# A change to a kernel

A Trainium2 kernel in raw Bass. Each change is traced through the code before it is run; then its result is given, and at the end why.

## The inputs

The reference program's inputs, by name, type and shape:

~~~text
x: float32 [2, 1024, 256]
ctx_1024: float32 [2, 77, 256]
mask_BxS2_ik0: int32 [2, 77]
g_xattn: float32 [1]
g_ffn: float32 [1]
L0_xattn_q_w: float32 [256, 256]
L0_xattn_q_b: float32 [256]
L0_xattn_k_w: float32 [256, 256]
L0_xattn_k_b: float32 [256]
L0_xattn_v_w: float32 [256, 256]
L0_xattn_v_b: float32 [256]
L0_ffn_gate_w: float32 [256, 8]
L0_ffn_w1: float32 [8, 256, 1024]
L0_ffn_w2: float32 [8, 1024, 256]
~~~

## The kernel

This version passes the check below. Parts that the changes do not touch are left out, as marked.

~~~python
from contextlib import ExitStack
import concourse.bass as bass
from concourse import mybir
F32 = mybir.dt.float32
F16 = mybir.dt.float16
BF16 = mybir.dt.bfloat16
I32 = mybir.dt.int32
ACT = mybir.ActivationFunctionType
ALU = mybir.AluOpType
AX = mybir.AxisListType
P = 128
MB = 128
EPS = 1e-5
WSCALE = 256.0
QSCALE = 16.0
MASKED = -1.0e30
UNROLL = 4
def at(t, n=1):
    return bass.ds(t, n)
def flamingo_moe_block(nc, x, ctxT, mask, g_xattn, g_ffn, wqT, q_b, wkT, k_b, wvT, v_b, gate_w, w1, w2, out):
    B, L, D = x.shape
    LK = mask.shape[1]
    H, HD = 16, D // 16
    E, _, F = w1.shape
    NT = B * L // P
    TB = L // P
    KD = D // P
    KF = F // P
    HG = P // HD
    NG = H // HG
    RG = 4
    PW = 2 * LK
    SW = 2 * PW
    HR = H // RG
    HK = H * LK
    NC = -(-HK // P)
    TAIL = HK - (NC - 1) * P
    VW = HD + 1
    CH = 3
    head0 = [min(P * c // LK, H - CH) for c in range(NC)]
    NP = B * L * 2 // (2 * MB)
    NU = 2 * NP + E - 1
    NJ = NP + E - 1
    units = [[2 * i, 2 * i + 1] if i < NP else [NP + i] for i in range(NJ)]
    first_unit = [u[0] for u in units] + [NU]
    first_step = [KF * MB // 512 * u for u in first_unit]
    sent = [MB // P * sum(len(units[n]) for n in range(i % 2, i + 1, 2)) * 16 for i in range(NJ)]
    RW = 2 * D + 2 + 2 * E
    TOK = slice(2 * D, 2 * D + 2)
    WTS = slice(2 * D + 2, RW)
    NS = 4
    CAP = B * L + MB
    DUMP = (E - 1) * CAP + B * L
    GT = UNROLL
    CONSTS = 11
    POOL_LOW = (1,)
    WCH = 4 * E
    LG = SW
    xs = nc.dram_tensor("token_rows", [E * CAP, RW // 2], I32).ap()
    with ExitStack() as ctx:
        def sb(name, shape, dt):
            return ctx.enter_context(nc.sbuf_tensor(name, shape, dt))
        def ps(name, shape, dt=F32):
            return ctx.enter_context(nc.psum_tensor(name, shape, dt))
        def sem(name):
            return ctx.enter_context(nc.semaphore(name))
        X = sb("X", [P, NT, D], F32)
        W = sb("W", [P, WCH + 2, 2, F], F16)
        Wf = W[:, :, :, :].rearrange("p n s f -> p (n s f)").bitcast(F32).rearrange("p (n f) -> p n f", f=F)
        We = W[:, 0:WCH, :, :].rearrange("p (e c) s f -> p e c s f", c=4)
        kbd = sb("kbd", [P, B, NG, 2, PW], F16)
        vbd = sb("vbd", [P, B, NC, CH * VW], F32)
        prob = sb("prob", [P, 2, HK], F32)
        probT = sb("probT", [P, NC * P], F32)
        rows = sb("rows", [P, GT, RW], F16)
        xn = sb("xn", [P, 2, D], F32)
        xnT = sb("xnT", [P, 2, 2, KD, P], F16)
        qT = sb("qT", [P, 2, 2, NG, P], F16)
        att = sb("att", [P, D], F32)
        xn2 = sb("xn2", [P, GT, D], F32)
        xn2T = sb("xn2T", [P, 2, D], F32)
        wqs = sb("wqs", [P, 2, KD, D], F16)
        lent = {"probT": [probT[:, :], 0],
                "prob": [prob[:, :, :].rearrange("p a b -> p (a b)"), 0]}
        def setup_view(n, where="probT"):
            room, o = lent[where]
            lent[where][1] = o + n
            assert o + n <= room.shape[1]
            return room[:, o:o + n]
# ... lines 90 to 99 left out
        spare = Wf[:, WCH:WCH + 2, :].rearrange("p n f -> p (n f)")
# ... lines 101 to 105 left out
        owner = setup_view(NU * E, "spare").rearrange("p (j e) -> p j e", j=NU)
        ownerS = setup_view(E * E, "spare").rearrange("p (j e) -> p j e", j=E)
        rowP = setup_view(NU * E, "spare")[0:1, :].rearrange("p (j e) -> p j e", j=NU)
        rowS = setup_view(E * E, "spare")[0:1, :].rearrange("p (j e) -> p j e", j=E)
        named = setup_view(NU * E, "spare")[0:1, :].rearrange("p (j e) -> p j e", j=NU)
        zrows = setup_view(RW // 2, "spare").bitcast(F16)
        weighed = xn[:, :, :].rearrange("p a d -> p (a d)")[:, 0:NU * E].rearrange("p (j e) -> p j e", j=NU)
        upto = setup_view(E * E, "spare").rearrange("p (e k) -> p e k", e=E)
        uexp, urow, srow = (probT[0:1, GT * RW // 2 + o:GT * RW // 2 + o + n]
                            for o, n in ((0, NU), (NU, NU), (2 * NU, E)))
        hid = lent["prob"][0][:, 0:NS * 512].rearrange("p (q n) -> p q n", q=NS)
        hidS = sb("hidS", [P, NS, 2, 512], F16)
        xb = rows[:, 0:4, :].rearrange("p (a h) d -> p a h d", a=2)
        xbT = probT[:, 0:4 * D].bitcast(F16).rearrange("p (a n) -> p a n", a=2)
        rows_late = probT[:, 0:GT * RW // 2].bitcast(F16).rearrange("p (t d) -> p t d", t=GT)
        yb = xn2[:, 0:4, :].rearrange("p (a h) d -> p a h d", a=2)
        gate = sb("gate", [P, KD, E], F32)
        ident = sb("ident", [P, P], F32)
        wscale = sb("wscale", [P, 1], F32)
        ident16 = sb("ident16", [P, P], F16)
        before = sb("before", [P, P], BF16)
# ... lines 127 to 133 left out
        kb = sb("kb", [P, NG], F32)
        gains = sb("gains", [P, 4], F32)
        gffn = sb("gffn", [P, 1], F32)
        iota_i = xn2[:, :, :].rearrange("p a d -> p (a d)")[:, 0:2 * NU].bitcast(I32).rearrange("p (s j) -> p s j", s=2)
        stat1 = xn2T[:, :, :].rearrange("p a d -> p (a d)")[:, 0:NT * 6].rearrange("p (t s) -> p t s", t=NT)
        mv1 = sb("mv1", [P, NT, 2], F32)
        ve1 = sb("ve1", [P, NT], F32)
        rstd1 = sb("rstd1", [P, NT], F32)
        neghalf = sb("neghalf", [P, NT], F32)
        held = sb("held", [P, 1], F32)
# ... lines 144 to 146 left out
        mv2 = sb("mv2", [P, 2, 2], F32)
        ve2 = sb("ve2", [P, 2, 1], F32)
# ... lines 149 to 157 left out
        slot = sb("slot", [P, 2, GT], F32)
        tokens = sb("tokens", [P, NT], I32)
        blk_tok = sb("blk_tok", [P, NU], I32)
        blk_w = sb("blk_w", [P, NU], F32)
        sloti_late = sb("sloti_late", [P, 2, GT], I32)
        sloti = sb("sloti", [P, 2, GT], I32)
        count = sb("count", [P, E], F32)
        desc = sb("desc", [P, E], F32)
        eoff = sb("eoff", [P, E], F32)
# ... lines 167 to 179 left out
        pT = ps("pT", [P, 512])
# ... lines 181 to 188 left out
        tbank = [pT[:, :], pO[:, :]]
# ... lines 190 to 196 left out
        const_made = sem("const_made")
# ... lines 198 to 233 left out
        o_ps = sem("o_ps")
# ... lines 235 to 238 left out
        mv2_done = sem("mv2_done")
        ve2_done = sem("ve2_done")
        rstd2_done = sem("rstd2_done")
        xn2_ready = sem("xn2_ready")
        row_hi = sem("row_hi")
        row_lo = sem("row_lo")
        xn2T_ps = sem("xn2T_ps")
        xn2T_sb = sem("xn2T_sb")
        logit_ps = sem("logit_ps")
        logit_sb = sem("logit_sb")
        w_hi = sem("w_hi")
        w_scaled = sem("w_scaled")
        w_lo = sem("w_lo")
# ... lines 252 to 256 left out
        slots_ready = sem("slots_ready")
        rows_sent = [sem(f"rows_sent{i}") for i in range(GT)]
        zero_made = sem("zero_made")
        dump_sent = sem("dump_sent")
# ... lines 261 to 263 left out
        xbT_ps = sem("xbT_ps")
        xbT_sb = sem("xbT_sb")
        h_ps = sem("h_ps")
# ... lines 267 to 273 left out
        row_meta = sem("row_meta")
        meta_done = sem("meta_done")
# ... lines 276 to 279 left out
        def some(count):
            return not isinstance(count, int) or count > 0
        def attention_steps(eng, step):
            for s in range(NT + 2 * UNROLL):
                step(s, s % UNROLL, s // UNROLL - 2 if s > 2 * UNROLL and s % UNROLL > 0 else None)
        def live(t):
            return not isinstance(t, int) or 0 <= t < NT
        def late(t):
            return isinstance(t, int) and t >= NT - GT
        def batch_of(eng, t):
            return t // TB if isinstance(t, int) else eng.snap(t // TB)
# ... lines 291 to 305 left out
            def load_expert(e):
                if some(e * 16):
                    sp.wait_ge(w_in[0], e * 16)
                sp.dma_start(Wf[:, at(e * 4 + 2, 2), :], w1r[:, at(e), :, :].rearrange("p o k f -> p (o k) f")
                             ).then_inc(w_in[0], 16)
                if some(e * 16):
                    sp.wait_ge(w_in[1], e * 16)
                sp.dma_start(Wf[:, at(e * 4 + 4, 2), :].rearrange("p c (f d) -> p c f d", d=D),
                             w2r[:, at(e), :, :, :].rearrange("p o c f d -> p (o c) f d")).then_inc(w_in[1], 16)
# ... lines 315 to 342 left out
        def _(pool):
# ... lines 344 to 390 left out
            def inverse_deviation(c):
                q = slice(c * NT // 4, (c + 1) * NT // 4)
                pool.wait_ge(mv1_done, (c + 1) * NT // 4)
                pool.tensor_scalar(ve1[:, q], mv1[:, q, 1], EPS, None, ALU.add).then_inc(ve1_done, 1)
                pool.wait_ge(ve1_done, c + 1)
                pool.tensor_tensor(rstd1[:, q], ve1[:, q], neghalf[:, q], ALU.pow).then_inc(rstd1_done, 1)
# ... lines 397 to 405 left out
            def stand_in_rows():
                pool.wait_ge(w_lo, WCH)
                pool.memset(zrows, 0.0).then_inc(zero_made, 1)
                pool.memset(upto[:, :, :], 1.0).then_inc(zero_made, 1)
                pool.wait_ge(zero_made, 2)
                pool.affine_select(out=upto[:, :, :], in_=upto[:, :, :], compare_op=ALU.is_ge, fill=0.0, base=0,
                                   pattern=[[1, E], [-1, E]], channel_multiplier=0).then_inc(zero_made, 1)
                pool.iota(zrows[:, TOK].bitcast(I32), pattern=[[0, 1]], base=B * L, channel_multiplier=1).then_inc(zero_made, 1)
                pool.wait_ge(zero_made, 4)
                pool.dma_start(xs[DUMP:DUMP + MB, :], zrows.bitcast(I32)).then_inc(dump_sent, 16)
                pool.dma_start(out[B * L:B * L + P, :], zrows[:, 0:2 * D].bitcast(F32)).then_inc(dump_sent, 16)
            def scatter(k, slots, rows):
                for c in range(2):
                    pool.indirect_dma_start(
                        out=xs[:, :], out_offset=bass.IndirectOffsetOnAxis(ap=slots[:, c, k:k + 1], axis=0),
                        in_=rows[:, k, :].bitcast(I32), in_offset=None).then_inc(rows_sent[k], 16)
            def step(s, u, grp):
                last = isinstance(grp, int) and grp == NT // GT - 1
                group = (sloti_late, rows_late) if last else (sloti, rows)
                if isinstance(s, int) and s == NT + 2:
                    stand_in_rows()
                if grp is not None and u == 3:
                    t0 = s - (2 * UNROLL + 3)
                    pool.wait_ge(row_lo, t0 + GT)
                    pool.wait_ge(slots_ready, grp + 1)
                    pool.wait_ge(row_meta, grp * 2 + 2)
                    pool.tensor_tensor(held[:, :], neghalf[:, 0:1], neghalf[:, 0:1], ALU.mult)
                    scatter(0, *group)
                    scatter(1, *group)
                t = s
                if live(t):
                    n = pool.snap(t + 1)
                    pool.wait_ge(const_made, CONSTS)
                    pool.wait_ge(w_scaled, n)
                    for c in (1, 0) if u in POOL_LOW else (1,):
                        pool.tensor_tensor(W[:, at(t * 2 + c), 1, :].rearrange("p o f -> p (o f)"),
                                           Wf[:, at(t * 2 + c + 2), :].rearrange("p o f -> p (o f)"),
                                           W[:, at(t * 2 + c), 0, :].rearrange("p o f -> p (o f)"),
                                           ALU.subtract).then_inc(w_lo, 1)
                if isinstance(s, int) and s == 1:
                    for c in range(1, 4):
                        inverse_deviation(c)
                t, a = s - 3, (u + 1) % 2
                if live(t):
                    pool.wait_ge(ve2_done, t + 1)
                    if some(t - 1):
                        pool.wait_ge(xn2_ready, t - 1)
                    pool.tensor_tensor(rstd2[:, a, :], ve2[:, a, :], neghalf[:, 0:1], ALU.pow).then_inc(rstd2_done, 1)
                t, r = s - 7, (u + 1) % GT
                if live(t) and not late(t):
                    pool.wait_ge(row_hi, t + 1)
                    pool.tensor_tensor(rows[:, r, D:2 * D], xn2[:, r, :], rows[:, r, 0:D],
                                       ALU.subtract).then_inc(row_lo, 1)
                if isinstance(s, int) and s == NT + 2 * UNROLL - 2:
                    for t in range(NT - GT, NT):
                        pool.wait_ge(row_hi, t + 1)
                        pool.tensor_tensor(rows_late[:, t % GT, D:2 * D], xn2[:, t % GT, :], rows_late[:, t % GT, 0:D],
                                           ALU.subtract).then_inc(row_lo, 1)
                if grp is not None and u == 3:
                    scatter(2, *group)
                    scatter(3, *group)
            attention_steps(pool, step)
            pool.wait_ge(x1_sent, 16 * NT)
            pool.wait_ge(dump_sent, 32)
            for i in range(NJ):
                pool.wait_ge(meta_done, 3 * (i + 1))
                if i > 0:
                    pool.wait_ge(y_out[(i - 1) % 2], sent[i - 1])
# ... lines 474 to 479 left out
        def _(act):
# ... lines 481 to 499 left out
            def step(s, u, grp):
                def probabilities_out(t, r):
                    act.wait_ge(pt_ps, t * 3 + r + 1)
                    if r == 0:
                        if some(t):
                            act.wait_ge(o_ps, t)
                    lo_c, hi_c = 4 * r, min(4 * r + 4, NC)
                    full = hi_c if hi_c < NC else NC - 1
                    last = act.activation(probT[:, lo_c * P:full * P], pP[:, r % 2, 0:(full - lo_c) * P], ACT.Copy)
                    if hi_c == NC:
                        last = act.activation(probT[0:TAIL, full * P:NC * P],
                                              pP[0:TAIL, r % 2, (full - lo_c) * P:(NC - lo_c) * P], ACT.Copy)
                    last.then_inc(pt_sb, 1)
                def weight_high(c):
                    act.activation(W[:, at(s * 2 + c), 0, :].rearrange("p o f -> p (o f)"),
                                   Wf[:, at(s * 2 + c + 2), :].rearrange("p o f -> p (o f)"),
                                   ACT.Copy, scale=WSCALE).then_inc(w_hi, 1)
# ... lines 517 to 558 left out
                if live(s):
                    n = act.snap(s * 2 + 2)
                    act.wait_ge(const_made, CONSTS)
                    act.wait_ge(w_hi, n)
                    for c in (1, 0) if u in POOL_LOW else (1,):
                        last = act.activation(Wf[:, at(s * 2 + c + 2), :].rearrange("p o f -> p (o f)"),
                                              Wf[:, at(s * 2 + c + 2), :].rearrange("p o f -> p (o f)"),
                                              ACT.Copy, scale=WSCALE)
                    last.then_inc(w_scaled, 1)
                t, r = s - 7, (u + 1) % GT
                if live(t) and not late(t):
                    if some((t - r) * 8):
                        act.wait_ge(rows_sent[r], (t - r) * 8)
                    act.wait_ge(xn2_ready, t + 1)
                    act.activation(rows[:, r, 0:D], xn2[:, r, :], ACT.Copy).then_inc(row_hi, 1)
                if isinstance(s, int) and s == NT + 2 * UNROLL - 2:
                    for t in range(NT - GT, NT):
                        act.wait_ge(o_ps, NT)
                        act.wait_ge(xn2_ready, t + 1)
                        act.activation(rows_late[:, t % GT, 0:D], xn2[:, t % GT, :], ACT.Copy).then_inc(row_hi, 1)
            attention_steps(act, step)
            def gelu(i):
                for n in range(first_step[i], first_step[i + 1]):
                    act.wait_ge(h_ps, n + 1)
                    if n + 1 > NS:
                        act.wait_ge(h_lo, n + 1 - NS)
                    act.activation(hid[:, n % NS, :], hbank[n % NS][:, 0:512], ACT.Gelu_apprx_tanh,
                                   scale=1.0 / WSCALE).then_inc(h_act, 1)
            def y_copy(i):
                act.wait_ge(h_used, first_step[i + 1])
                act.wait_ge(meta_done, 3 * (i + 1))
                if i > 1:
                    act.wait_ge(y_out[i % 2], sent[i - 2])
                for h, n in enumerate(units[i]):
                    act.activation(yb[:, i % 2, h, :], ybank[i % 2][:, h * D:(h + 1) * D], ACT.Copy,
                                   scale=blk_w[:, n:n + 1]).then_inc(y_sb, 1)
            gelu(0)
            for i in range(1, NJ):
                gelu(i)
                y_copy(i - 1)
            y_copy(NJ - 1)
        @block.tensor
        def _(pe):
            pe.wait_ge(kv_in, 64)
            for g in range(NG):
                for k in range(KD):
                    mm = pe.matmul(pK[:, g * B * LK:(g + 1) * B * LK], wk[:, k, g * P:(g + 1) * P], cT[:, k, :],
                                   start=(k == 0), stop=(k == KD - 1))
            mm.then_inc(k_ps, 1)
            for b in range(B):
                for k in range(KD):
# ... lines 610 to 626 left out
            def step(s, u, grp):
                tp, ap = s - 3, (u + 1) % 2
                def probabilities(r):
                    if some(tp * 3 + max(r - 1, 0)):
                        pe.wait_ge(pt_sb, tp * 3 + max(r - 1, 0))
                    for c in range(4 * r, min(4 * r + 4, NC)):
                        n = P if c < NC - 1 else TAIL
                        mm = pe.transpose(pP[0:n, r % 2, (c - 4 * r) * P:(c - 4 * r + 1) * P],
                                          prob[:, ap, c * P:c * P + n], ident[:, :])
                    mm.then_inc(pt_ps, 1)
                def values(r):
                    pe.wait_ge(pt_sb, tp * 3 + r + 1)
                    for c in range(4 * r, min(4 * r + 4, NC)):
                        n = P if c < NC - 1 else TAIL
                        mm = pe.matmul(pO[:, head0[c] * VW:(head0[c] + CH) * VW], probT[0:n, c * P:(c + 1) * P],
                                       vbd[0:n, at(b), c, :].rearrange("p o n -> p (o n)"),
                                       start=(c == 0), stop=(c == NC - 1), skip_group_check=True)
                    return mm
# ... lines 645 to 648 left out
                    pe.wait_ge(prob_ready, tp + 1)
                    probabilities(0)
                    probabilities(1)
                t, r = s - 5, (u - 5) % GT
                if live(t):
                    pe.wait_ge(xn2_ready, t + 1)
                    pe.wait_ge(xnT_lo, min(s, NT) if isinstance(s, int) else s)
                    if some(NG * min(s, NT) if isinstance(s, int) else NG * s):
                        pe.wait_ge(q_lo, NG * min(s, NT) if isinstance(s, int) else NG * s)
                    for k in range(KD):
                        mm = pe.transpose(pT[:, k * P:(k + 1) * P], xn2[:, r, k * P:(k + 1) * P], ident[:, :])
                    mm.then_inc(xn2T_ps, 1)
                if live(tp):
                    if some(tp):
# ... lines 663 to 713 left out
                if live(t):
# ... lines 715 to 725 left out
                    for qs, ks in ((0, 0), (0, 1), (1, 0)):
                        for g in range(NG):
                            for r in range(RG):
                                mm = pe.matmul(pS[:, r, g * PW:(g + 1) * PW], qT[r * 32:(r + 1) * 32, a, qs, g, :],
                                               kbd[r * 32:(r + 1) * 32, at(b), g, ks, :].rearrange("p o n -> p (o n)"),
                                               start=False, stop=(qs == 1 and g == NG - 1))
                    mm.then_inc(s_ps, 1)
            attention_steps(pe, step)
            pe.wait_ge(blk_ready, 3)
            pe.wait_ge(w_lo, WCH)
            ereg = pe.alloc_register("block_expert")
            def load_x(i):
                w = len(units[i]) * P
                pe.wait_ge(xb_in[i % 2], sent[i])
                if i > 1:
                    pe.wait_ge(xbT_sb, i - 1)
                for h in range(len(units[i])):
                    for n in range(2 * KD):
                        mm = pe.transpose(tbank[i % 2].bitcast(F16)[:, n * w + h * P:n * w + (h + 1) * P],
                                          xb[:, i % 2, h, n * P:(n + 1) * P], ident16[:, :])
                mm.then_inc(xbT_ps, 1)
            def expert_of(i):
                pe.reg_load(ereg, blk_e[0:1, i:i + 1])
                return pe.snap(ereg, min_val=0, max_val=E - 1)
            def up(i):
# ... lines 751 to 753 left out
                xT = xbT[:, i % 2, 0:2 * KD * w].rearrange("p (s k n) -> p s k n", s=2, k=KD)
                pe.wait_ge(xbT_sb, i + 1)
                for s in range(first_step[i], first_step[i + 1]):
                    if s + 1 > NS:
# ... lines 758 to 796 left out
        def _(dve):
            def statistics(c):
                dve.wait_ge(x_in[c], 16)
                for t in range(c * NT // 4, (c + 1) * NT // 4):
                    dve.bn_stats(stat1[:, t, :], X[:, t, :]).then_inc(stat1_done, 1)
                for t in range(c * NT // 4, (c + 1) * NT // 4):
                    dve.wait_ge(stat1_done, t + 1)
                    dve.bn_aggr(mv1[:, t, :], stat1[:, t, :]).then_inc(mv1_done, 1)
# ... lines 805 to 821 left out
            SELECT = 20
            def wide(v):
                return v.rearrange("p (t o) -> p t o", o=1).broadcast_to([P, GT, E])
            def shift_logits(g, t0):
                dve.wait_ge(logit_sb, t0 + GT)
                lg = logit[:, at(t0, GT), :]
                dve.tensor_reduce(rv["max"][:, :], lg, AX.X, ALU.max).then_inc(route_done, 1)
                dve.wait_ge(route_done, g * 26 + 1)
                dve.tensor_tensor(rt["shift"][:, :, :], lg, wide(rv["max"][:, :]), ALU.subtract).then_inc(route_done, 1)
            def select_experts(g, t0):
                R, V = rt, rv
                base = g * 26
                n = 2
                def done(ins):
                    nonlocal n
                    n += 1
                    ins.then_inc(route_done, 1)
                def after():
                    dve.wait_ge(route_done, base + n)
# ... lines 841 to 883 left out
                dve.tensor_tensor(R["w1"][:, :, :], oh1, wide(comb[:, 0, :]), ALU.mult).then_inc(share_done, 1)
                dve.tensor_tensor(R["w2"][:, :, :], oh2, wide(comb[:, 1, :]), ALU.mult).then_inc(share_done, 1)
            def give_slots(g, t0):
                R = rt
# ... lines 888 to 891 left out
                def done(ins):
                    nonlocal n
                    n += 1
                    ins.then_inc(route_done, 1)
                def after():
                    dve.wait_ge(route_done, base + n)
# ... lines 898 to 908 left out
                after()
                done(dve.tensor_reduce(slot[:, 0, :], R["s1"][:, :, :], AX.X, ALU.add))
                done(dve.tensor_reduce(slot[:, 1, :], R["s2"][:, :, :], AX.X, ALU.add))
                last = isinstance(g, int) and g == NT // GT - 1
                rec = rows_late if last else rows
                dve.wait_ge(row_hi, t0 + GT)
                dve.wait_ge(share_done, g * 2 + 2)
                dve.wait_ge(tokens_made, 1)
                dve.tensor_copy(rec[:, :, TOK].bitcast(I32), tokens[:, at(t0, GT)].rearrange("p (t o) -> p t o", o=1)).then_inc(row_meta, 1)
                dve.tensor_tensor(rec[:, :, WTS].bitcast(F32), R["w1"][:, :, :], R["w2"][:, :, :], ALU.add).then_inc(row_meta, 1)
                after()
                dve.tensor_scalar((sloti_late if last else sloti)[:, :, :], slot[:, :, :], 0.0, None, ALU.add).then_inc(slots_ready, 1)
                assert n == 26, n
            def normalise(t, a):
                if some(t - 1):
                    dve.wait_ge(xnT_ps, t - 1)
                dve.tensor_scalar(xn[:, a, :], X[:, at(t), :].rearrange("p o d -> p (o d)"),
                                  mv1[:, at(t), 0], rstd1[:, at(t)], ALU.subtract,
                                  ALU.mult).then_inc(xn_ready, 1)
            def block_diagonal_keys():
                dve.wait_ge(kT_lo, 1)
                dve.wait_ge(pair_made, 1)
                for g in range(NG):
                    for h in range(2):
                        dve.tensor_tensor(
                            kbd[:, 0, g, h, :].rearrange("p (j k) -> p j k", j=2),
                            kTs[:, h, g, 0:LK].rearrange("p (o k) -> p o k", o=1).broadcast_to([P, 2, LK]),
                            pairm[:, :, :].broadcast_to([P, 2, LK]), ALU.mult).then_inc(kbd_done, 1)
                dve.wait_ge(mask_in, 16)
                dve.tensor_scalar(maskrow[:, :, 0, :], maski[:, :, :],
                                  0.0, MASKED, ALU.is_gt, ALU.mult).then_inc(mask_done, 1)
            def block_diagonal_values():
                dve.wait_ge(vc_ps, 1)
                dve.wait_ge(chunk_made, -(-(LK + P) // LK) + 2 * NC + 10)
                for b in range(B):
                    for n in range(2):
                        hc = NC // 2
                        src = pP[:, n, 0:hc * B * CH * VW].rearrange("p (c b h w) -> p b c h w", b=B, c=hc, h=CH)
                        dve.tensor_tensor(vbd[:, b, n * hc:(n + 1) * hc, :].rearrange("p c (h w) -> p c h w", h=CH),
                                          src[:, b, :, :, :],
                                          chunkm[:, n * hc:(n + 1) * hc, :].rearrange("p c (h o) -> p c h o", o=1).broadcast_to(
                                              [P, hc, CH, VW]), ALU.mult).then_inc(vbd_done, 1)
            def step(s, u, grp):
# ... lines 952 to 966 left out
                if live(t):
# ... lines 968 to 975 left out
                    def shift(r0):
                        dve.tensor_tensor(shifted[:, r0:r0 + 2, :, :], scores[:, r0:r0 + 2, :, :],
                                          peak[:, r0:r0 + 2, :].rearrange("p r (h o) -> p r h o", o=1).broadcast_to([P, 2, HR, LK]),
                                          ALU.subtract).then_inc(shift_done, 1)
                    shift(0)
                t, a = s, u % 2
                if live(t):
                    dve.wait_ge(xnT_hi, t + 1)
                    dve.tensor_tensor(xnT[:, a, 1, :, :], pT[:, 0:KD * P].rearrange("p (k n) -> p k n", k=KD),
                                      xnT[:, a, 0, :, :], ALU.subtract).then_inc(xnT_lo, 1)
                t, a = s - 2, u % 2
                if live(t):
                    shift(2)
                t, a, r = s - 4, u % 2, u % GT
                if live(t):
                    dve.wait_ge(rstd2_done, t + 1)
                    if some(t - GT + 1):
                        dve.wait_ge(xn2T_ps, t - GT + 1)
                        dve.wait_ge(row_lo, t - GT + 1)
                    dve.tensor_scalar(xn2[:, r, :], X[:, at(t), :].rearrange("p o d -> p (o d)"), mv2[:, a, 0:1],
                                      rstd2[:, a, :], ALU.subtract, ALU.mult).then_inc(xn2_ready, 1)
                t, a = s - 3, (u + 1) % 2
                if live(t):
                    dve.wait_ge(o_ps, t + 1)
                    heads = pO[:, 0:H * VW].rearrange("p (h w) -> p h w", h=H)
                    dve.reciprocal(rsum[:, a, :], heads[:, :, HD]).then_inc(rsum_done, 1)
# ... lines 1002 to 1010 left out
                    n = dve.snap(t + 1)
                    dve.wait_ge(const_made, CONSTS)
                    dve.wait_ge(x1_done, n)
                    dve.bn_stats(stat2[:, a, :], xt).then_inc(stat2_done, 1)
                    n = dve.snap(t + 1)
                    dve.wait_ge(const_made, CONSTS)
                    dve.wait_ge(stat2_done, n)
                    dve.bn_aggr(mv2[:, a, :], stat2[:, a, :]).then_inc(mv2_done, 1)
                    dve.wait_ge(mv2_done, t + 1)
                    dve.tensor_scalar(ve2[:, a, :], mv2[:, a, 1:2], EPS, None, ALU.add).then_inc(ve2_done, 1)
                t = s
                if live(t) and u not in POOL_LOW:
                    dve.wait_ge(w_hi, t * 2 + 2)
                    dve.scalar_tensor_tensor(out=W[:, at(t * 2), 1, :].rearrange("p o f -> p (o f)"),
                                             in0=Wf[:, at(t * 2 + 2), :].rearrange("p o f -> p (o f)"), scalar=WSCALE,
                                             in1=W[:, at(t * 2), 0, :].rearrange("p o f -> p (o f)"),
                                             op0=ALU.mult, op1=ALU.subtract).then_inc(w_lo, 1)
                if isinstance(s, int) and s == 0:
                    block_diagonal_keys()
# ... lines 1030 to 1046 left out
            def fin(ins, n=1):
                nonlocal nfin
                nfin += n
                ins.then_inc(final_done, 1)
                dve.wait_ge(final_done, nfin)
            def blkdone(ins):
                ins.then_inc(blk_ready, 1)
# ... lines 1054 to 1068 left out
            def by_unit(v, n):
                return v.rearrange("p (j o) -> p j o", o=1).broadcast_to([v.shape[0], n, E])
            def by_expert(v, n):
                return v.rearrange("p (o e) -> p o e", o=1).broadcast_to([v.shape[0], n, E])
# ... lines 1073 to 1091 left out
            fin(dve.tensor_reduce(uexp, named[:, :, :], AX.X, ALU.add))
            dve.tensor_copy(blk_e[:, NP:NJ], uexp[:, 2 * NP:NU]).then_inc(final_done, 1)
            blkdone(dve.tensor_reduce(blk_e[:, 0:NP], uexp[:, 0:2 * NP].rearrange("p (j o) -> p j o", o=2), AX.X, ALU.max))
            nfin += 1
            dve.wait_ge(final_done, nfin)
            def xb_copy(i):
                c = len(units[i])
                n, w = first_unit[i], c * P
                dve.wait_ge(xbT_ps, i + 1)
                if i > 1:
                    dve.wait_ge(h_ps, first_step[i - 1])
                dve.tensor_copy(xbT[:, i % 2, 0:2 * KD * w], tbank[i % 2].bitcast(F16)[:, 0:2 * KD * w]).then_inc(xbT_sb, 1)
                rec = xb[:, i % 2, 0:c, :]
                dve.tensor_copy(blk_tok[:, n:n + c].rearrange("p (h o) -> p h o", o=1), rec[:, :, TOK].bitcast(I32)).then_inc(meta_done, 1)
                dve.tensor_tensor(weighed[:, n:n + c, :], rec[:, :, WTS].bitcast(F32), owner[:, n:n + c, :], ALU.mult).then_inc(meta_done, 1)
                dve.wait_ge(meta_done, 3 * i + 2)
                dve.tensor_reduce(blk_w[:, n:n + c], weighed[:, n:n + c, :], AX.X, ALU.add).then_inc(meta_done, 1)
            def split(i):
                for s in range(first_step[i], first_step[i + 1]):
                    dve.wait_ge(h_act, s + 1)
                    if s + 1 > NS:
                        dve.wait_ge(h_used, s + 1 - NS)
                    n = s % NS
                    dve.tensor_copy(hidS[:, n, 0, :], hid[:, n, :]).then_inc(h_hi, 1)
                    dve.wait_ge(h_hi, s + 1)
                    dve.tensor_tensor(hidS[:, n, 1, :], hid[:, n, :], hidS[:, n, 0, :], ALU.subtract).then_inc(h_lo, 1)
# ... lines 1118 to 1123 left out
def kernel(**inputs):
# ... lines 1125 to 1127 left out
    def laid(a):
        return np.ascontiguousarray(a)
# ... lines 1130 to 1148 left out
    args = [nc.dram_tensor("in_" + n, a.shape, mybir.dt.from_np(a.dtype), kind="ExternalInput").ap()
            for n, a in given.items()]
    out = nc.dram_tensor("out_0", [given["x"][..., 0].size + P, given["x"].shape[-1]], F32, kind="ExternalOutput").ap()
# ... lines 1152 to 1155 left out
~~~

## The check

Each version is built for the chip and then run in the instruction-level simulator with its race detector on. The run must end, and the outputs must be finite and agree with the reference within bounds. A version can fail by a data race, a semaphore race, a deadlock, NaN or inf, wrong values, a read of memory that it has not written, or a refusal by the build. The simulator fills memory that was never written with NaN and refuses most reads of bytes that still belong to an earlier tile.

## Change 1, to the kernel above

~~~diff
--- before.py
+++ after.py
@@ -45,18 +45,19 @@
     first_unit = [u[0] for u in units] + [NU]
     first_step = [KF * MB // 512 * u for u in first_unit]
     sent = [MB // P * sum(len(units[n]) for n in range(i % 2, i + 1, 2)) * 16 for i in range(NJ)]
-    RW = 2 * D + 2 + 2 * E
-    TOK = slice(2 * D, 2 * D + 2)
-    WTS = slice(2 * D + 2, RW)
+    RW = D + 1 + E
+    TOK = slice(D, D + 1)
+    WTS = slice(D + 1, RW)
     NS = 4
     CAP = B * L + MB
     DUMP = (E - 1) * CAP + B * L
     GT = UNROLL
     CONSTS = 11
     POOL_LOW = (1,)
+    PIECE = 256
     WCH = 4 * E
     LG = SW
-    xs = nc.dram_tensor("token_rows", [E * CAP, RW // 2], I32).ap()
+    xs = nc.dram_tensor("token_rows", [E * CAP, RW], I32).ap()
     with ExitStack() as ctx:
         def sb(name, shape, dt):
             return ctx.enter_context(nc.sbuf_tensor(name, shape, dt))
@@ -72,12 +73,11 @@
         vbd = sb("vbd", [P, B, NC, CH * VW], F32)
         prob = sb("prob", [P, 2, HK], F32)
         probT = sb("probT", [P, NC * P], F32)
-        rows = sb("rows", [P, GT, RW], F16)
+        rows = sb("rows", [P, 2 * GT, RW], F32)
         xn = sb("xn", [P, 2, D], F32)
         xnT = sb("xnT", [P, 2, 2, KD, P], F16)
         qT = sb("qT", [P, 2, 2, NG, P], F16)
         att = sb("att", [P, D], F32)
-        xn2 = sb("xn2", [P, GT, D], F32)
         xn2T = sb("xn2T", [P, 2, D], F32)
         wqs = sb("wqs", [P, 2, KD, D], F16)
         lent = {"probT": [probT[:, :], 0],
@@ -108,17 +108,16 @@
         rowP = setup_view(NU * E, "spare")[0:1, :].rearrange("p (j e) -> p j e", j=NU)
         rowS = setup_view(E * E, "spare")[0:1, :].rearrange("p (j e) -> p j e", j=E)
         named = setup_view(NU * E, "spare")[0:1, :].rearrange("p (j e) -> p j e", j=NU)
-        zrows = setup_view(RW // 2, "spare").bitcast(F16)
+        zrows = setup_view(RW, "spare")
         weighed = xn[:, :, :].rearrange("p a d -> p (a d)")[:, 0:NU * E].rearrange("p (j e) -> p j e", j=NU)
         upto = setup_view(E * E, "spare").rearrange("p (e k) -> p e k", e=E)
-        uexp, urow, srow = (probT[0:1, GT * RW // 2 + o:GT * RW // 2 + o + n]
+        uexp, urow, srow = (probT[0:1, 4 * D + o:4 * D + o + n]
                             for o, n in ((0, NU), (NU, NU), (2 * NU, E)))
         hid = lent["prob"][0][:, 0:NS * 512].rearrange("p (q n) -> p q n", q=NS)
         hidS = sb("hidS", [P, NS, 2, 512], F16)
         xb = rows[:, 0:4, :].rearrange("p (a h) d -> p a h d", a=2)
         xbT = probT[:, 0:4 * D].bitcast(F16).rearrange("p (a n) -> p a n", a=2)
-        rows_late = probT[:, 0:GT * RW // 2].bitcast(F16).rearrange("p (t d) -> p t d", t=GT)
-        yb = xn2[:, 0:4, :].rearrange("p (a h) d -> p a h d", a=2)
+        yb = rows[:, 4:8, 0:D].rearrange("p (a h) d -> p a h d", a=2)
         gate = sb("gate", [P, KD, E], F32)
         ident = sb("ident", [P, P], F32)
         wscale = sb("wscale", [P, 1], F32)
@@ -134,7 +133,7 @@
         kb = sb("kb", [P, NG], F32)
         gains = sb("gains", [P, 4], F32)
         gffn = sb("gffn", [P, 1], F32)
-        iota_i = xn2[:, :, :].rearrange("p a d -> p (a d)")[:, 0:2 * NU].bitcast(I32).rearrange("p (s j) -> p s j", s=2)
+        iota_i = rows[:, :, :].rearrange("p a d -> p (a d)")[:, 0:2 * NU].bitcast(I32).rearrange("p (s j) -> p s j", s=2)
         stat1 = xn2T[:, :, :].rearrange("p a d -> p (a d)")[:, 0:NT * 6].rearrange("p (t s) -> p t s", t=NT)
         mv1 = sb("mv1", [P, NT, 2], F32)
         ve1 = sb("ve1", [P, NT], F32)
@@ -159,8 +158,7 @@
         tokens = sb("tokens", [P, NT], I32)
         blk_tok = sb("blk_tok", [P, NU], I32)
         blk_w = sb("blk_w", [P, NU], F32)
-        sloti_late = sb("sloti_late", [P, 2, GT], I32)
-        sloti = sb("sloti", [P, 2, GT], I32)
+        sloti = sb("sloti", [P, 2, 2, GT], I32)
         count = sb("count", [P, E], F32)
         desc = sb("desc", [P, E], F32)
         eoff = sb("eoff", [P, E], F32)
@@ -240,8 +238,7 @@
         ve2_done = sem("ve2_done")
         rstd2_done = sem("rstd2_done")
         xn2_ready = sem("xn2_ready")
-        row_hi = sem("row_hi")
-        row_lo = sem("row_lo")
+        xbT_hi = sem("xbT_hi")
         xn2T_ps = sem("xn2T_ps")
         xn2T_sb = sem("xn2T_sb")
         logit_ps = sem("logit_ps")
@@ -413,57 +410,46 @@
                 pool.iota(zrows[:, TOK].bitcast(I32), pattern=[[0, 1]], base=B * L, channel_multiplier=1).then_inc(zero_made, 1)
                 pool.wait_ge(zero_made, 4)
                 pool.dma_start(xs[DUMP:DUMP + MB, :], zrows.bitcast(I32)).then_inc(dump_sent, 16)
-                pool.dma_start(out[B * L:B * L + P, :], zrows[:, 0:2 * D].bitcast(F32)).then_inc(dump_sent, 16)
-            def scatter(k, slots, rows):
+                pool.dma_start(out[B * L:B * L + P, :], zrows[:, 0:D]).then_inc(dump_sent, 16)
+            def scatter(k, g):
                 for c in range(2):
                     pool.indirect_dma_start(
-                        out=xs[:, :], out_offset=bass.IndirectOffsetOnAxis(ap=slots[:, c, k:k + 1], axis=0),
-                        in_=rows[:, k, :].bitcast(I32), in_offset=None).then_inc(rows_sent[k], 16)
+                        out=xs[:, :], out_offset=bass.IndirectOffsetOnAxis(ap=sloti[:, g % 2, c, k:k + 1], axis=0),
+                        in_=rows[:, g % 2 * GT + k, :].bitcast(I32), in_offset=None).then_inc(rows_sent[k], 16)
             def step(s, u, grp):
-                last = isinstance(grp, int) and grp == NT // GT - 1
-                group = (sloti_late, rows_late) if last else (sloti, rows)
-                if isinstance(s, int) and s == NT + 2:
+                if s == NT + 2:
                     stand_in_rows()
                 if grp is not None and u == 3:
-                    t0 = s - (2 * UNROLL + 3)
-                    pool.wait_ge(row_lo, t0 + GT)
+                    pool.wait_ge(xn2_ready, (grp + 1) * GT)
                     pool.wait_ge(slots_ready, grp + 1)
                     pool.wait_ge(row_meta, grp * 2 + 2)
                     pool.tensor_tensor(held[:, :], neghalf[:, 0:1], neghalf[:, 0:1], ALU.mult)
-                    scatter(0, *group)
-                    scatter(1, *group)
-                t = s
-                if live(t):
-                    n = pool.snap(t + 1)
-                    pool.wait_ge(const_made, CONSTS)
-                    pool.wait_ge(w_scaled, n)
+                    scatter(0, grp)
+                    scatter(1, grp)
+                    if grp == NT // GT - 1:
+                        scatter(2, grp)
+                        scatter(3, grp)
+                if u == 0 and s >= 3 * GT:
+                    scatter(2, s // GT - 3)
+                    scatter(3, s // GT - 3)
+                if live(s):
+                    pool.wait_ge(w_scaled, s + 1)
                     for c in (1, 0) if u in POOL_LOW else (1,):
-                        pool.tensor_tensor(W[:, at(t * 2 + c), 1, :].rearrange("p o f -> p (o f)"),
-                                           Wf[:, at(t * 2 + c + 2), :].rearrange("p o f -> p (o f)"),
-                                           W[:, at(t * 2 + c), 0, :].rearrange("p o f -> p (o f)"),
-                                           ALU.subtract).then_inc(w_lo, 1)
-                if isinstance(s, int) and s == 1:
+                        for n in range(0, F, PIECE):
+                            ins = pool.tensor_tensor(W[:, s * 2 + c, 1, n:n + PIECE], Wf[:, s * 2 + c + 2, n:n + PIECE],
+                                                     W[:, s * 2 + c, 0, n:n + PIECE], ALU.subtract)
+                        ins.then_inc(w_lo, 1)
+                if s == 1:
                     for c in range(1, 4):
                         inverse_deviation(c)
                 t, a = s - 3, (u + 1) % 2
                 if live(t):
-                    pool.wait_ge(ve2_done, t + 1)
+                    pool.wait_ge(mv2_done, t + 1)
                     if some(t - 1):
                         pool.wait_ge(xn2_ready, t - 1)
+                    pool.tensor_scalar(ve2[:, a, :], mv2[:, a, 1:2], EPS, None, ALU.add).then_inc(ve2_done, 1)
+                    pool.wait_ge(ve2_done, t + 1)
                     pool.tensor_tensor(rstd2[:, a, :], ve2[:, a, :], neghalf[:, 0:1], ALU.pow).then_inc(rstd2_done, 1)
-                t, r = s - 7, (u + 1) % GT
-                if live(t) and not late(t):
-                    pool.wait_ge(row_hi, t + 1)
-                    pool.tensor_tensor(rows[:, r, D:2 * D], xn2[:, r, :], rows[:, r, 0:D],
-                                       ALU.subtract).then_inc(row_lo, 1)
-                if isinstance(s, int) and s == NT + 2 * UNROLL - 2:
-                    for t in range(NT - GT, NT):
-                        pool.wait_ge(row_hi, t + 1)
-                        pool.tensor_tensor(rows_late[:, t % GT, D:2 * D], xn2[:, t % GT, :], rows_late[:, t % GT, 0:D],
-                                           ALU.subtract).then_inc(row_lo, 1)
-                if grp is not None and u == 3:
-                    scatter(2, *group)
-                    scatter(3, *group)
             attention_steps(pool, step)
             pool.wait_ge(x1_sent, 16 * NT)
             pool.wait_ge(dump_sent, 32)
@@ -565,17 +551,6 @@
                                               Wf[:, at(s * 2 + c + 2), :].rearrange("p o f -> p (o f)"),
                                               ACT.Copy, scale=WSCALE)
                     last.then_inc(w_scaled, 1)
-                t, r = s - 7, (u + 1) % GT
-                if live(t) and not late(t):
-                    if some((t - r) * 8):
-                        act.wait_ge(rows_sent[r], (t - r) * 8)
-                    act.wait_ge(xn2_ready, t + 1)
-                    act.activation(rows[:, r, 0:D], xn2[:, r, :], ACT.Copy).then_inc(row_hi, 1)
-                if isinstance(s, int) and s == NT + 2 * UNROLL - 2:
-                    for t in range(NT - GT, NT):
-                        act.wait_ge(o_ps, NT)
-                        act.wait_ge(xn2_ready, t + 1)
-                        act.activation(rows_late[:, t % GT, 0:D], xn2[:, t % GT, :], ACT.Copy).then_inc(row_hi, 1)
             attention_steps(act, step)
             def gelu(i):
                 for n in range(first_step[i], first_step[i + 1]):
@@ -592,8 +567,18 @@
                 for h, n in enumerate(units[i]):
                     act.activation(yb[:, i % 2, h, :], ybank[i % 2][:, h * D:(h + 1) * D], ACT.Copy,
                                    scale=blk_w[:, n:n + 1]).then_inc(y_sb, 1)
+            def x_high(i):
+                n = len(units[i]) * D
+                act.wait_ge(xbT_ps, i + 1)
+                if i > 1:
+                    act.wait_ge(h_ps, first_step[i - 1])
+                act.activation(xbT[:, i % 2, 0:n], tbank[i % 2][:, 0:n], ACT.Copy).then_inc(xbT_hi, 1)
+            x_high(0)
+            x_high(1)
             gelu(0)
             for i in range(1, NJ):
+                if i + 1 < NJ:
+                    x_high(i + 1)
                 gelu(i)
                 y_copy(i - 1)
             y_copy(NJ - 1)
@@ -649,14 +634,14 @@
                     pe.wait_ge(prob_ready, tp + 1)
                     probabilities(0)
                     probabilities(1)
-                t, r = s - 5, (u - 5) % GT
+                t, r = s - 5, (s - 5) % (2 * GT)
                 if live(t):
                     pe.wait_ge(xn2_ready, t + 1)
                     pe.wait_ge(xnT_lo, min(s, NT) if isinstance(s, int) else s)
                     if some(NG * min(s, NT) if isinstance(s, int) else NG * s):
                         pe.wait_ge(q_lo, NG * min(s, NT) if isinstance(s, int) else NG * s)
                     for k in range(KD):
-                        mm = pe.transpose(pT[:, k * P:(k + 1) * P], xn2[:, r, k * P:(k + 1) * P], ident[:, :])
+                        mm = pe.transpose(pT[:, k * P:(k + 1) * P], rows[:, r, k * P:(k + 1) * P], ident[:, :])
                     mm.then_inc(xn2T_ps, 1)
                 if live(tp):
                     if some(tp):
@@ -740,9 +725,9 @@
                 if i > 1:
                     pe.wait_ge(xbT_sb, i - 1)
                 for h in range(len(units[i])):
-                    for n in range(2 * KD):
-                        mm = pe.transpose(tbank[i % 2].bitcast(F16)[:, n * w + h * P:n * w + (h + 1) * P],
-                                          xb[:, i % 2, h, n * P:(n + 1) * P], ident16[:, :])
+                    for k in range(KD):
+                        mm = pe.transpose(tbank[i % 2][:, k * w + h * P:k * w + (h + 1) * P],
+                                          xb[:, i % 2, h, k * P:(k + 1) * P], ident[:, :])
                 mm.then_inc(xbT_ps, 1)
             def expert_of(i):
                 pe.reg_load(ereg, blk_e[0:1, i:i + 1])
@@ -909,15 +894,13 @@
                 after()
                 done(dve.tensor_reduce(slot[:, 0, :], R["s1"][:, :, :], AX.X, ALU.add))
                 done(dve.tensor_reduce(slot[:, 1, :], R["s2"][:, :, :], AX.X, ALU.add))
-                last = isinstance(g, int) and g == NT // GT - 1
-                rec = rows_late if last else rows
-                dve.wait_ge(row_hi, t0 + GT)
+                rec = rows[:, g % 2 * GT:(g % 2 + 1) * GT, :]
                 dve.wait_ge(share_done, g * 2 + 2)
                 dve.wait_ge(tokens_made, 1)
                 dve.tensor_copy(rec[:, :, TOK].bitcast(I32), tokens[:, at(t0, GT)].rearrange("p (t o) -> p t o", o=1)).then_inc(row_meta, 1)
-                dve.tensor_tensor(rec[:, :, WTS].bitcast(F32), R["w1"][:, :, :], R["w2"][:, :, :], ALU.add).then_inc(row_meta, 1)
-                after()
-                dve.tensor_scalar((sloti_late if last else sloti)[:, :, :], slot[:, :, :], 0.0, None, ALU.add).then_inc(slots_ready, 1)
+                dve.tensor_tensor(rec[:, :, WTS], R["w1"][:, :, :], R["w2"][:, :, :], ALU.add).then_inc(row_meta, 1)
+                after()
+                dve.tensor_scalar(sloti[:, g % 2, :, :], slot[:, :, :], 0.0, None, ALU.add).then_inc(slots_ready, 1)
                 assert n == 26, n
             def normalise(t, a):
                 if some(t - 1):
@@ -986,13 +969,13 @@
                 t, a = s - 2, u % 2
                 if live(t):
                     shift(2)
-                t, a, r = s - 4, u % 2, u % GT
+                t, a, r = s - 4, u % 2, (s - 4) % (2 * GT)
                 if live(t):
                     dve.wait_ge(rstd2_done, t + 1)
-                    if some(t - GT + 1):
-                        dve.wait_ge(xn2T_ps, t - GT + 1)
-                        dve.wait_ge(row_lo, t - GT + 1)
-                    dve.tensor_scalar(xn2[:, r, :], X[:, at(t), :].rearrange("p o d -> p (o d)"), mv2[:, a, 0:1],
+                    if t >= 2 * GT:
+                        dve.wait_ge(xn2T_ps, t - 2 * GT + 1)
+                        dve.wait_ge(rows_sent[t % GT], 32 * (t // GT - 1))
+                    dve.tensor_scalar(rows[:, r, 0:D], X[:, at(t), :].rearrange("p o d -> p (o d)"), mv2[:, a, 0:1],
                                       rstd2[:, a, :], ALU.subtract, ALU.mult).then_inc(xn2_ready, 1)
                 t, a = s - 3, (u + 1) % 2
                 if live(t):
@@ -1016,8 +999,6 @@
                     dve.wait_ge(const_made, CONSTS)
                     dve.wait_ge(stat2_done, n)
                     dve.bn_aggr(mv2[:, a, :], stat2[:, a, :]).then_inc(mv2_done, 1)
-                    dve.wait_ge(mv2_done, t + 1)
-                    dve.tensor_scalar(ve2[:, a, :], mv2[:, a, 1:2], EPS, None, ALU.add).then_inc(ve2_done, 1)
                 t = s
                 if live(t) and u not in POOL_LOW:
                     dve.wait_ge(w_hi, t * 2 + 2)
@@ -1097,13 +1078,12 @@
             def xb_copy(i):
                 c = len(units[i])
                 n, w = first_unit[i], c * P
-                dve.wait_ge(xbT_ps, i + 1)
-                if i > 1:
-                    dve.wait_ge(h_ps, first_step[i - 1])
-                dve.tensor_copy(xbT[:, i % 2, 0:2 * KD * w], tbank[i % 2].bitcast(F16)[:, 0:2 * KD * w]).then_inc(xbT_sb, 1)
+                dve.wait_ge(xbT_hi, i + 1)
+                dve.tensor_tensor(xbT[:, i % 2, KD * w:2 * KD * w], tbank[i % 2][:, 0:KD * w], xbT[:, i % 2, 0:KD * w],
+                                  ALU.subtract).then_inc(xbT_sb, 1)
                 rec = xb[:, i % 2, 0:c, :]
                 dve.tensor_copy(blk_tok[:, n:n + c].rearrange("p (h o) -> p h o", o=1), rec[:, :, TOK].bitcast(I32)).then_inc(meta_done, 1)
-                dve.tensor_tensor(weighed[:, n:n + c, :], rec[:, :, WTS].bitcast(F32), owner[:, n:n + c, :], ALU.mult).then_inc(meta_done, 1)
+                dve.tensor_tensor(weighed[:, n:n + c, :], rec[:, :, WTS], owner[:, n:n + c, :], ALU.mult).then_inc(meta_done, 1)
                 dve.wait_ge(meta_done, 3 * i + 2)
                 dve.tensor_reduce(blk_w[:, n:n + c], weighed[:, n:n + c, :], AX.X, ALU.add).then_inc(meta_done, 1)
             def split(i):
~~~

### Trace

1. The diff in order.
 - RW, TOK, WTS: the record becomes D+1+E fp32 words. xs takes RW words per row.
 - `rows` becomes [P, 8, RW] F32. `xn2`, `rows_late` and `sloti_late` go.
 - zrows, uexp/urow/srow, `yb`, `iota_i` and `sloti` are re-laid.
 - Semaphores row_hi and row_lo go; xbT_hi comes.
 - Pool: new scatter placement, low halves cut into 256-column pieces, the const_made wait dropped, ve2 moved here, the row subtraction removed.
 - ACT: the row copies go and `x_high` comes.
 - PE: transposes read `rows`, and load_x transposes fp32.
 - DVE: give_slots, the normalised row, ve2 and xb_copy change.

2. Record sizes. Old RW//2 = (2D+2+2E)/2 = D+1+E words; new RW = D+1+E. xs, zrows and every DMA payload keep their word count. NG = 16/(P/HD), and D = 256 gives HD = 16, NG = 2, KD = 2, which fits `tbank` being used over 2·KD·w fp16 columns. SBUF growth with D = 256 is 16(257+E) − 4096 = 16+16E bytes, a little over a hundred for E near 8. The full total cannot be formed.

3. Aliases. uexp begins at probT word 4D, and xbT covers words 0:4D, so they are disjoint. Could uexp overwrite live probT? DVE has waited `o_ps` for every t up to NT before this tail, and PE's value matmuls end before it. iota_i still occupies the first 2·NU words of the buffer whose first row write is t=0. That write sits behind rstd2_done, ve2_done and mv2_done, while DVE has also passed const_made before bn_stats. The conversion that reads iota_i is not printed, so its exact place stays open; the buffer's first write is at the same point as in xn2.

4. Scatter schedule. grp is s//4−2 for s>8 and u>0. s=11 gives grp 0 and sends k=0,1. s=12 has u=0, and 12//4−3 = 0 sends k=2,3. A middle trip: s=15 gives group 1 k=0,1, and s=16 gives k=2,3. The u=0 trips end at s=NT+4, group NT/4−2. At s=NT+7, grp = NT/4−1 sends all four. Each (k, group) goes out once, so rows_sent[k] ends at 32·NT/4 = 8·NT as before.

5. What does a scatter read? Records g%2·4+k come from DVE: the first D words by tensor_scalar, counted in `xn2_ready`, then TOK and WTS, counted in `row_meta`. Pool waits (grp+1)·4, grp·2+2 and slots_ready grp+1. The u=0 scatters follow these waits in Pool's order. No word of the row is unwritten.

6. Row reuse. t=8 on DVE at s=12 rewrites row 0: it waits xn2T_ps ≥ 1 and rows_sent[0] ≥ 32·(2−1) = 32, which is group 0's two DMAs. t=11 at s=15 waits rows_sent[3] ≥ 32. t=12 waits xn2T_ps ≥ 5 and 64 on k=0. PE's r = (s−5)%8 matches DVE's (s−4)%8 for the same t. sloti[g%2] and the TOK words are rewritten for g+2 at u=3, s=4g+19, after all four k waits (t=4g+8..4g+11, s up to 4g+15).

7. Can another group's increments satisfy those waits? The Trainium skill warns that two DMAs in flight on one semaphore can fill a count. Group 1's k=3 goes at Pool s=16. Pool at s=15 must first pass mv2_done ≥ 13, which DVE issues at s=15 after its t=11 row write and wait. k=0..2 waits lie in earlier steps than slots_ready 2. At the end, Pool s=NT+3 has no live t. There scatter(3, NT/4−2) depends on slots_ready, while DVE's t=NT−1 wait is in the same step s=NT+3. The call to give_slots in DVE's step is left out. If it comes after the row write, the order is sound; if before, the overlap would be possible. This stays a residual risk only.

8. Deadlock over the ring? DVE s=12 needs Pool's s=11 scatter, which needs slots_ready from DVE's s=11. DVE s=14 needs k=2, sent at the head of Pool s=12 before its w_scaled wait; Pool's s=11 asks mv2_done 9, DVE s=11. All dependencies run backwards.

9. ve2 on Pool. bn_aggr for t writes mv2[a] while Pool may still read t−2's value. DVE's step s first waits rstd2_done ≥ (s−4)+1 = t, so Pool has finished through t−1. ve2[a] and rstd2[a] are reused after xn2_ready ≥ t−1, meaning token t−2 is consumed. Pool waits on its own ve2_done before the pow. Operands are [P,1] in SBUF, legal for Pool.

10. Dropped const_made wait. In the steps, neghalf is first used by Pool at s=1, after `w_scaled` ≥ 1. ACT issues that after const_made ≥ CONSTS, so the order is inherited.

11. Pieces. Only the last piece increments w_lo. Each Q7 core executes its own partitions of successive instructions in order, and the semaphore needs all eight cores, so earlier pieces have landed. Pieces read Wf chunk 2s+c+2 and write W chunk 2s+c: no overlap. Increments stay two per step. F must be a multiple of 256; KF·MB/512 being whole steps gives F a multiple of 512 per single unit.

12. Expert phase. fp32 transposes fill KD·w = 512 words at most, the same bytes the fp16 form used, one bank, with fp32 input and `ident`. ACT's x_high writes halves 0:KD·w, since len·D = 2·len·128. DVE waits xbT_hi i+1, subtracts into KD·w:2KD·w and raises xbT_sb. It takes one PSUM input and one SBUF input, which is legal. PE's xbT_sb wait covers ACT's half through that chain. ACT and DVE never share the bank at once, and PE rewrites it after xbT_sb ≥ i−1.

13. xbT reuse: x_high(i) for i>1 waits h_ps ≥ first_step[i−1], so up(i−2) is finished. DVE inherits this through xbT_hi.

14. Does x_high(i+1) before gelu(i) stall? It needs load_x(i+1), whose wait is xbT_sb ≥ i, hence xb_copy(i−1), plus up(i−1). ACT issued gelu(i−1) earlier, and x_high(i−1) earlier still. x_high(1) before gelu(0) needs load_x(1). If up(0) came first on PE, it would have KF/2 steps against NS=4. The PE and DVE main loops are left out, yet natural pipelined orders run free.

15. yb over rows 4:8. y_copy waits meta_done, which follows a gather of records. The gather can only be correct after all scatters, so the last group's rows are free. xb over rows 0:4 is the same: PE's transposes fed the logits and slots. TOK is one 4-byte word, bitcast cleanly. `zrows[:, 0:D]` matches out's D columns.

16. Weighing. No certain fault appears. The riskiest new access is DVE's rewrite of rows r for t≥8, closed by `dve.wait_ge(rows_sent[t % GT], 32 * (t // GT - 1))` with the xn2T_ps wait. What remains is step 7's final trip and the unseen loop orders. The forecast is a pass.

Verdict before the run: it passes the check (chance of passing: 77 in 100).

### Result

The version failed with a semaphore race.

~~~text
SemaphoreRace: Pool (I-912) increments semaphore 173:rows_sent3 from 64 to 80 and is not ordered after DVE (I-13481)'s wait for it >= 64, which can be met by Pool (I-860) (incremented it to 48), Pool (I-863) (incremented it to 64) and also by Pool (I-863) (incremented it to 64) and this update: on hardware the wait may pass after either.
~~~

## Trying a fix

Step 7 found this at its final trip. With NT = 16, I-13481 is DVE's t=15 wait for 64 on rows_sent3. I-860 and I-863 are group 1's scatters, I-912 group 2's first. Pool needs xn2_ready 16 before group 2's k=3 scatter.

~~~diff
--- before.py
+++ after.py
@@ -421,5 +421,5 @@
                     stand_in_rows()
                 if grp is not None and u == 3:
-                    pool.wait_ge(xn2_ready, (grp + 1) * GT)
+                    pool.wait_ge(xn2_ready, min((grp + 2) * GT, NT))
                     pool.wait_ge(slots_ready, grp + 1)
                     pool.wait_ge(row_meta, grp * 2 + 2)
~~~

For group 2 Pool now waits xn2_ready 16 at s=19. DVE raises it after its t=15 wait, so I-912 follows that wait. The required rstd2_done 16 comes from Pool s=18 and the 64 from Pool s=16, so no printed cycle appears. Groups 0 and 1 ask for 8 and 12, reached in DVE's same step. Left-out loop orders or an aliasing fault hidden so far are the remaining risk. Chance of passing: 81 in 100.

The patched version failed with a data race.

~~~text
RaceCondition: Single-core race (core 0)
WRITE(held) without proper synchronization with prior op WRITE(held) which is Pool instruction #203, but this WRITE is only synchronized with Pool instructions through #202.
Prior Instruction I-891 :  PL TensorTensor wait:S[row_meta]>=6 out=[dt.float32@held_set:[[1, 128], [1, 1]]] in=[dt.float32@neghalf_set:[[16, 128], [1, 1]], dt.float32@neghalf_set:[[16, 128], [1, 1]]] op=AluOpType.mult 
Current Instruction I-919 :  PL TensorTensor wait:S[row_meta]>=8 out=[dt.float32@held_set:[[1, 128], [1, 1]]] in=[dt.float32@neghalf_set:[[16, 128], [1, 1]], dt.float32@neghalf_set:[[16, 128], [1, 1]]] op=AluOpType.mult 
~~~

### A second try, on top of the first

The rows_sent3 fault is gone; its cause was right, and a fault it hid now shows. I-891 waits row_meta 6, so it is group 2's write of `held` at s=19; I-919 waits 8, group 3's at s=23. Pool #203 is the earlier write, and the later is ordered only through #202. In earlier gaps a Pool wait on ve2_done covers the last `held` write. The last live t=15 runs at s=18, stand_in_rows too, so no Pool compute or self-wait lies between s=19 and s=23. The change removed the row_lo subtractions there, whose chain likely gave the order. A completion count on `held` itself, awaited before the next write, supplies it for every group. Placing that wait first leaves row_meta as the wait next to `held`.

~~~diff
--- before.py
+++ after.py
@@ -240,4 +240,5 @@
         xn2_ready = sem("xn2_ready")
         xbT_hi = sem("xbT_hi")
+        held_done = sem("held_done")
         xn2T_ps = sem("xn2T_ps")
         xn2T_sb = sem("xn2T_sb")
@@ -421,8 +422,10 @@
                     stand_in_rows()
                 if grp is not None and u == 3:
+                    if some(grp):
+                        pool.wait_ge(held_done, grp)
                     pool.wait_ge(xn2_ready, min((grp + 2) * GT, NT))
                     pool.wait_ge(slots_ready, grp + 1)
                     pool.wait_ge(row_meta, grp * 2 + 2)
-                    pool.tensor_tensor(held[:, :], neghalf[:, 0:1], neghalf[:, 0:1], ALU.mult)
+                    pool.tensor_tensor(held[:, :], neghalf[:, 0:1], neghalf[:, 0:1], ALU.mult).then_inc(held_done, 1)
                     scatter(0, grp)
                     scatter(1, grp)
~~~

Each write of `held` raises held_done once, and group 3 waits for 3, so I-919 follows the completion of I-891. Increments and waits are all Pool's, in order, so neither a count race nor a deadlock can come of them. The change frees row_hi and row_lo and adds xbT_hi; held_done brings the semaphore total back to the original. What weighs against a pass is the expert phase, with its aliases over `rows` and left-out loops, which no message has reached. Chance of passing: 78 in 100.

The patched version passed the check.

The run confirms the patched version passes; it was not run on a chip. The `xn2_ready` wait cures the rows_sent3 order and `held_done` orders the writes of `held`. The first edit orders more than this race needs: k=0, k=1 and k=2 of group 2 now wait too, and groups 0 and 1 wait for a higher count. "likely gave the order" can be firmer: Pool's printed row_lo wait for 16 at s=23 follows its own subtractions at s=22.

## Why change 1 failed

A wait for a count is safe from an uncounted increment that can supply it in place of a counted one only if that increment is ordered after the wait or after the increments that it counted. Here it was ordered after neither. The Trainium skill's page on DMA gives the hazard: two DMAs in flight on one semaphore can fill each other's count. On a chip, DVE could then overwrite row 7 while group 1's scatter still reads it. That is real harm, though it needs a slow earlier DMA (not run).

In the passing kernel ACT's highest rows_sent wait, at t=11, fed `row_hi` and then `row_lo`, which Pool awaited before group 2. The last group used `rows_late`.

The second fault has its own rule: the checker wants a completion edge between two Pool writes of the same bytes, and issue order on Pool is not such an edge. No printed line reads `held`, and both writes store the same product, so no wrong value follows from the printed code. On the printed code, then, `held_done` only satisfies the check; the `xn2_ready` wait removes the fault that a chip could meet.

The trace in hindsight. Step 7 found the place: "Pool s=NT+3 has no live t", with `scatter(3, NT/4−2)` against DVE's t=NT−1 wait. It then called this "a residual risk only", and step 16 forecast a pass. The scatter itself is issued at s=NT+4, as step 4 has it; its slots_ready wait is at s=NT+3. Step 7 left open whether slots_ready comes after the row write, and the forecast leaned on the safe order. The message settles it, though the call is not printed: had DVE raised slots_ready to 3 after its t=15 wait, I-912 would have been ordered after that wait. The printed lines already showed that `mv2_done`, the wait that orders the middle trips, vanishes in the tail, and that the block `if u == 0 and s >= 3 * GT:` has no wait of its own. No printed edge guarded the last trip.

Step 6 is right that the DVE wait names the needed count, but a count protects a row only if no uncounted increment can supply it in place of a counted one. Step 16's "closed by" that line is false for t=15, where one can; the same step names the final trip as what remains, yet forecasts a pass.

Step 1 lists the row subtraction as removed, but no step asks what else its increments ordered. The writes of `held` depended on them in the same tail.

To carry over. When DMAs of successive groups share one semaphore and a DMA, a wait or an edge between them changes, check for every wait, the last one above all, that each increment it does not count is ordered after that wait or after the increments that it counts. An edge borrowed from another token's work ends when that token is no longer live. When a counted instruction is removed, look for every other pair, a scratch write included, that its increment and wait had ordered.
